# A change to a kernel

A Trainium2 kernel in raw Bass. Each change is traced through the code before it is run; then its result is given, and at the end why.

## The inputs

From the reference program:

~~~python
kernel_name = 'mk_decoder_postln_d1_seqx_r8_9a57c4'
~~~

The reference program's inputs, by name, type and shape:

~~~text
x: float32 [2, 256, 512]
ctx_4096: float32 [2, 512, 512]
L0_attn_ln_w: float32 [512]
L0_attn_ln_b: float32 [512]
L0_attn_Wq: float32 [512, 512]
L0_attn_Wk: float32 [128, 512]
L0_attn_Wv: float32 [128, 512]
L0_attn_Wo: float32 [512, 512]
L0_xattn_x1_scale: float32 [1]
L0_xattn_x1_zp: float32 [1]
L0_xattn_x2_scale: float32 [1]
L0_xattn_x2_zp: float32 [1]
L0_ffn_gate_qweight: int32 [64, 1376]
L0_ffn_gate_scales: float32 [4, 1376]
L0_ffn_gate_qzeros: int32 [4, 172]
L0_ffn_gate_g_idx: int32 [512]
L0_ffn_up_qweight: int32 [64, 1376]
L0_ffn_up_scales: float32 [4, 1376]
L0_ffn_up_qzeros: int32 [4, 172]
L0_ffn_up_g_idx: int32 [512]
L0_ffn_down_qweight: int32 [172, 512]
L0_ffn_down_scales: float32 [10, 512]
L0_ffn_down_qzeros: int32 [10, 64]
L0_ffn_down_g_idx: int32 [1376]
~~~

## The kernel

This version passes the check below. Parts that the changes do not touch are left out, as marked.

~~~python
from contextlib import ExitStack
import concourse.bass as bass
from concourse import mybir
F32, BF16, FP16, I32 = mybir.dt.float32, mybir.dt.bfloat16, mybir.dt.float16, mybir.dt.int32
ALU, ACT, AX = mybir.AluOpType, mybir.ActivationFunctionType, mybir.AxisListType
P = 128
B, S, D = 2, 256, 512
TILES = B * S // P
TPB = S // P
DC = D // P
HEADS, KV, DH = 32, 8, 16
REP = HEADS // KV
QKC = (HEADS + KV) * DH // P
WQ, WK, WV = 0, HEADS * DH, (HEADS + KV) * DH
WALL = (HEADS + 2 * KV) * DH
SET = 8
SETS = HEADS // SET
PAIRS = SET // 2
KROWS = 4 * DH + 2
INTER = 1376
FC = -(-INTER // P)
GU, GD = D // P, INTER // P
MAGIC = 12582912.0
QB = 127.0
LN_EPS = 1e-5
ACT_MIN = 1e-5
PIECES = [(0, 512), (512, 512), (1024, INTER - 1024)]
def fwidth(j):
    return min(P, INTER - j * P)
def down_rows(j):
    if j < 8:
        return j, 8
    if j < 10:
        return 1024 + (j - 8), 2
    return 1280, 1
def gather_units():
    return [("gu", (m, c, p)) for p in range(len(PIECES)) for m in range(2) for c in range(DC)] + \
           [("down", j) for j in range(FC)]
def post_steps(b):
    return [(k, b) for k in ("attn_max", "attn_round", "attn_T", "attn_proj", "attn_ln", "ln_T", "ctx_mm", "ctx_ln", "x2_T")]
LEAD = 6
SLOTS = B * SETS * PAIRS
DOWN_EARLY = 5
DOWN_CUTS = [(0, 4), (4, 8), (8, FC)]
def spread(steps, first, last):
    return [(first + n * (last - first) // len(steps), step) for n, step in enumerate(steps)]
def make_plan():
    plan = [("const", 0), ("wsum", 0), ("ln1", 0), ("xqT", 0), ("xqT", 1), ("wscale", 0), ("ln1", 1), ("xqT", 2), ("xqT", 3),
            ("weights", 0), ("rowscale", 0), ("rowscale", 1), ("indices", 0)]
    plan += [("qk", (b, c)) for b in range(B) for c in (QKC - 1, *range(QKC - 1))] + [("qk_end", 0)]
    plan += [("v", t) for t in range(TILES)] + [("split", 0), ("ints", 0)]
    maxima = [("max", (s, q, pair)) for s in range(B * SETS) for q in range(TPB) for pair in range(PAIRS)]
    def max_steps(first, last):
        out = []
        for kind, (s, q, pair) in maxima[first:last]:
            out.append((kind, (s, q, pair)))
            if pair == PAIRS - 1:
                out.append(("max_end", (s, q)))
                if q == TPB - 1:
                    out.append(("maxT", s))
        return out
    extra = {z: [] for z in range(SLOTS + 1)}
    gather = gather_units()
    gu, down = gather[:6 * 4], gather[6 * 4:]
    half = SLOTS // B
    for z, step in spread(gu, 0, half) + spread(post_steps(0), half + 2, half + 9) + spread(down[:DOWN_EARLY], half, SLOTS):
        extra[z].append(step)
    ffn = [("ffn", (0, j)) for j in range(FC)]
    for z, step in spread(ffn[:6], half + 10, SLOTS):
        extra[z].append(step)
    ffn = ffn[6:]
    down = down[DOWN_EARLY:]
    lead = max_steps(0, 2 * LEAD)
    ctx = [("ctx_prep", (b, c)) for b in range(B) for c in range(2)]
    plan += lead[:4] + ctx[:1] + lead[4:8] + ctx[1:2] + lead[8:12] + [("onehots", 0)] + ctx[2:3] + lead[12:] + ctx[3:] + [("split_end", 0)]
    for z in range(SLOTS):
        ms = max_steps(2 * (z + LEAD), 2 * (z + LEAD) + 2)
        plan += ms[:1] + [("st", (z // 2, z % 2))] + ms[1:]
        e = list(extra[z])
        plan += e[:1]
        if z % 2 == 0 and z >= 2:
            plan += [("pv", z // 2 - 1)]
        if z % PAIRS == 1 and z > PAIRS:
            plan += [("norm", z // PAIRS - 1)]
        plan += e[1:]
        if z in (2, 3):
            plan += [("ctx_sum", z - 2)]
    plan += [("pv", SLOTS // 2 - 1), ("norm", B * SETS - 1)]
    post = post_steps(1)
    fill = ffn + down[:2] + [("down_mm", (0, 0, c)) for c in range(2)] + down[2:4] + [("down_mm", (0, 0, 2)), ("down_out", (0, 0))] + \
        [("down_mm", (0, 1, c)) for c in range(3)] + [("down_out", (0, 1))]
    fill = ffn[:] + [down[0], down[1], down[2], down[3], down[4], down[5]]
    for u in range(TPB):
        fill += [("down_mm", (0, u, c)) for c in range(3)] + [("down_out", (0, u))]
    for n, step in enumerate(post):
        k0, k1 = n * len(fill) // len(post), (n + 1) * len(fill) // len(post)
        plan += [step] + fill[k0:k1]
    plan += [("ffn", (1, j)) for j in range(FC)]
    for u in range(TPB):
        plan += [("down_mm", (1, u, c)) for c in range(3)]
    plan += [("down_out", (1, u)) for u in range(TPB)]
    return plan
def decoder_layer(nc, x, ctx, wT, woT, ln_w, ln_b, qscal, gidx, sc_all, zq_all, qg, qu, qd, cst, shifts, out):
    plan = make_plan()
    with ExitStack() as stack:
        def sb(name, shape, dt):
            return stack.enter_context(nc.sbuf_tensor(name, shape, dt))
        def sem(name):
            return stack.enter_context(nc.semaphore(name))
        state = sb("state", [P, TILES, D], F32)
        gb = sb("gb", [P, 2, D], F32)
# ... lines 112 to 135 left out
        w_gu = sb("w_gu", [P, 2, DC, INTER], F32)
# ... lines 137 to 139 left out
        ctx_raw = w_gu[:, 0, 0:3, :].rearrange("p c n -> p (c n)")[:, 0:B * DC * D].rearrange(
            "p (b c n) -> p b c n", b=B, c=DC)
        qk_halves = w_up_flat[:, 0:(QKC + 1) * 2 * S // 2].bitcast(FP16).rearrange(
            "p (c a t) -> p c a t", a=2, c=QKC + 1)
        packed = [w_gu[:, m, DC - 1, :].bitcast(I32) for m in range(2)]
        packed_down = sb("packed_down", [P, 3, D], I32)
# ... lines 146 to 156 left out
        ones = sb("ones", [P, P], F32)
        ones16 = sb("ones16", [P, P], BF16)
        rowcode = sb("rowcode", [P, 3, P], F32)
        gix = sb("gix", [P, 19], I32)
# ... lines 161 to 171 left out
        recip = sb("recip", [P, 2, 2, PAIRS], F32)
        scal = sb("scal", [P, 4], F32)
        gate_act = trig
        diag = probs_flat[:, 0:TILES * P].rearrange("p (u t) -> p u t", u=TILES)
        w_abs = probs_flat[:, DC * D:2 * DC * D].rearrange("p (c n) -> p c n", c=DC)
        def tmp16(u):
            return tmp[:, u, 0, 0:D // 2].bitcast(BF16)
        magic = small[:, 0:1]
        half_neg = small[:, 1:2]
        top, mid = small[:, 2:3], small[:, 3:4]
        inv_n = small[:, 4:8]
        wsum = small[:, 8:12]
# ... lines 184 to 186 left out
        inv_s = small[:, 24:26]
# ... lines 188 to 190 left out
        st_bank = stack.enter_context(nc.psum_tensor("st_bank", [P, 4, 512], F32))
        dve_bank = [stack.enter_context(nc.psum_tensor(f"dve_bank{i}", [P, 512], F32)) for i in range(2)]
        pv_bank = stack.enter_context(nc.psum_tensor("pv_bank", [P, 512], F32))
        act_bank = stack.enter_context(nc.psum_tensor("act_bank", [P, 512], F32))
        in_x, in_w, in_wo, in_gb, in_cst, in_s = [sem(f"in_x{b}") for b in range(B)], sem("in_w"), sem("in_wo"), sem("in_gb"), sem("in_cst"), sem("in_s")
        in_ctx, in_q, in_sc, in_qd, in_trig = [sem(f"in_ctx{b}") for b in range(B)], sem("in_q"), sem("in_sc"), sem("in_qd"), sem("in_trig")
        dve_step = sem("dve_step")
# ... lines 198 to 201 left out
        abank_full, abank_done = sem("abank_full"), sem("abank_done")
        wsum_ready, wscale_ready, w_scaled = sem("wsum_ready"), sem("wscale_ready"), sem("w_scaled")
        w_ready = sem("w_ready")
        const_ready = sem("const_ready")
# ... lines 206 to 212 left out
        ctx_step, ctx_ready = sem("ctx_step"), sem("ctx_ready")
# ... lines 214 to 225 left out
        centred_ready = sem("centred_ready")
        down_full, down_free = sem("down_full"), sem("down_free")
        out_ready, stored = sem("out_ready"), sem("stored")
        scratch = nc.dram_tensor("qk_scratch", [B, QKC + 1, P, 2, S], FP16, kind="Internal").ap()
# ... lines 230 to 232 left out
        for kind, i in plan:
# ... lines 234 to 236 left out
        def wait_taken(eng, item):
            eng.wait_ge(pair_free[item % 2], item // 2 + 1)
        def wait_exp(eng, n, part):
            wait_taken(eng, st_items["st", (n, part)])
        block = stack.enter_context(nc.Block())
        taken = {}
        n = 0
        for kind, i in plan:
# ... lines 245 to 248 left out
        def unit_size(unit):
            kind, i = unit
            return (P, PIECES[i[2]][1]) if kind == "gu" else (fwidth(i), D)
        class Ring:
            def __init__(self, slots):
                self.n, self.slots = 0, slots
            def fill(self, eng, free):
                if self.n >= self.slots:
                    eng.wait_ge(free, self.n - self.slots + 1)
                self.n += 1
                return (self.n - 1) % self.slots
            def take(self, eng, full):
                self.n += 1
                eng.wait_ge(full, self.n)
                return (self.n - 1) % self.slots
        class Pairs:
            def __init__(self):
                self.n = 0
            def fill(self, pe):
                if self.n >= 2:
                    pe.wait_ge(pair_free[self.n % 2], self.n // 2)
                self.n += 1
                return (self.n - 1) % 2
            def take(self, eng=None):
                self.n += 1
                if eng is not None:
                    eng.wait_ge(pair_full, self.n)
                return (self.n - 1) % 2
        @block.sync
        def _(sp):
# ... lines 279 to 286 left out
            sp.dma_start(trig[:, :, :], cst[:, P:P + 2 * S]).then_inc(in_trig, 16)
            sp.dma_start(scal[:, :], qscal).then_inc(in_s, 16)
            sp.dma_start(shift[:, :], shifts).then_inc(in_s, 16)
            sp.dma_start(gix[:, :], gidx).then_inc(in_s, 16)
            sp.dma_start(zq[96:P, :], zq_all).then_inc(in_sc, 16)
            sp.dma_start(rowcode[:, :, :], cst[:, P + 2 * S:4 * P + 2 * S]).then_inc(in_s, 16)
            halves = 0
            for kind, i in plan:
                if kind == "qk":
                    b, c = i
                    halves += 1
                    sp.wait_ge(halves_ready, halves)
                    n = 2 if c == QKC - 1 else 1
                    sp.dma_start(scratch[b, c:c + n].rearrange("c p a t -> p c (a t)"),
                                 qk_halves[:, c:c + n, :, :].rearrange("p c a t -> p c (a t)")).then_inc(scratch_ready, 16)
                    if halves % QKC == 0:
                        sp.wait_ge(scratch_ready, 16 * halves)
                        for r, a, kc in ((0, 0, QKC - 1), (1, 0, QKC), (2, 1, QKC), (3, 1, QKC - 1)):
                            dst = qk_stack[DH * r:DH * (r + 1), b, :, :]
                            src = scratch[b, :, :, a, :].rearrange("c (j d) t -> d (c j) t", d=DH)
                            sp.dma_start(dst[:, 0:HEADS, :], src[:, 0:HEADS, :]).then_inc(stack_ready[b], 16)
                            sp.dma_start(dst[:, HEADS:, :], src[:, kc * KV:(kc + 1) * KV, :]).then_inc(stack_ready[b], 16)
                if kind == "weights":
                    for b in range(B):
                        sp.dma_start(ctx_raw[:, b, :, :], ctx[:, b, :, :]).then_inc(in_ctx[b], 16)
                if kind == "rowscale" and i == B - 1:
                    sp.wait_ge(w_ready, 2)
# ... lines 314 to 317 left out
                if kind == "maxT":
                    s = i
                    sp.wait_ge(abank_done, taken["maxT", s, s])
                    b, h0 = s // SETS, SET * (s % SETS)
                    for a in range(2):
                        sp.dma_start(qk_stack[4 * DH + a:4 * DH + a + 1, b, h0:h0 + SET, :],
                                     maxT[SET * a:SET * (a + 1), s % 2, :]).then_inc(m_stacked[s % 2], 16)
                if kind == "down_out":
                    b, u = i
                    t = TPB * b + u
                    sp.wait_ge(out_ready, t + 1)
                    sp.dma_start(out.rearrange("b (u p) d -> p (b u) d", p=P)[:, t, :],
                                 state[:, t, :]).then_inc(stored, 16)
            sp.wait_ge(stored, 16 * TILES)
        @block.tensor
        def _(pe):
            ring, aring, pairs = Ring(2), Ring(1), Pairs()
            rows = [0]
            def transpose_rows(k):
                rows[0] += 1
                pe.wait_ge(rowq_ready, rows[0])
                aring.fill(pe, abank_done)
                dst = act_bank[:, 0:D // 2].bitcast(BF16)
                src = tmp16(k)
                for c in range(DC):
                    last = pe.transpose(dst[:, c * P:(c + 1) * P], src[:, c * P:(c + 1) * P], ident16[:, :])
                last.then_inc(abank_full, 1)
            for kind, i in plan:
                if kind == "wscale":
                    pe.wait_ge(wsum_ready, 4)
                    k = ring.fill(pe, bank_free)
                    pe.matmul(dve_bank[k][:, 0:4], ones[:, :], wsum, start=True, stop=True).then_inc(bank_full, 1)
                if kind == "xqT":
                    if i == 0:
                        pe.wait_ge(const_ready, 1)
                    transpose_rows(i % TPB)
                if kind == "rowscale":
                    b = i
                    pe.wait_ge(diag_ready, b + 1)
                    k = ring.fill(pe, bank_free)
                    for u in range(TPB):
                        last = pe.matmul(dve_bank[k][:, u * P:(u + 1) * P], ones[:, :], diag[:, TPB * b + u, :], start=True, stop=True)
                    last.then_inc(bank_full, 1)
                if kind == "qk":
                    b, c = i
                    pe.wait_ge(w_ready, 1)
                    pe.wait_ge(abank_done, taken["xqT", TPB * b + TPB - 1, TPB * b + TPB - 1])
                    k = ring.fill(pe, bank_free)
                    for a, w in enumerate((w_q, w_swap)):
                        for kc in range(DC):
                            last = pe.matmul(dve_bank[k][:, a * S:(a + 1) * S], w[:, kc, c * P:(c + 1) * P],
                                             rowT[:, kc, b * S:(b + 1) * S], start=(kc == 0), stop=(kc == DC - 1))
                    last.then_inc(bank_full, 1)
                if kind == "v":
                    aring.fill(pe, abank_done)
                    for kc in range(DC):
                        last = pe.matmul(act_bank[:, 0:P], rowT[:, kc, i * P:(i + 1) * P], w_q[:, kc, WV:WALL],
                                         start=(kc == 0), stop=(kc == DC - 1))
                    last.then_inc(abank_full, 1)
                if kind == "ctx_sum":
                    pe.wait_ge(ctx_ready, 2 * (i + 1))
                    k = ring.fill(pe, bank_free)
                    for kc in range(DC):
                        last = pe.matmul(dve_bank[k][:, :], ones16[:, :], ctx_q[:, i, kc, :],
                                         start=(kc == 0), stop=(kc == DC - 1))
                    last.then_inc(bank_full, 1)
                if kind == "onehots":
                    pe.wait_ge(onehotT_ready, 1)
                    for n0 in range(0, 19, 8):
                        aring.fill(pe, abank_done)
                        n1 = min(19, n0 + 8)
                        dst = act_bank[:, :].bitcast(BF16)
                        for n in range(n0, n1):
                            last = pe.transpose(dst[:, (n - n0) * P:(n - n0 + 1) * P], onehotT[:, n, :], ident16[:, :])
                        last.then_inc(abank_full, 1)
                if kind == "max":
                    s, q, pair = i
                    b, h0 = s // SETS, SET * (s % SETS)
                    if i == (SETS * b, 0, 0):
                        pe.wait_ge(stack_ready[b], 16 * 8)
                    k = ring.fill(pe, bank_free)
                    for e in range(2):
                        h = h0 + 2 * pair + e
                        last = pe.matmul(dve_bank[k][:, e * S:(e + 1) * S], qk_stack[0:4 * DH, b, h, q * P:(q + 1) * P],
                                         qk_stack[0:4 * DH, b, HEADS + h // REP, :], start=True, stop=True)
                    last.then_inc(bank_full, 1)
                if kind == "maxT":
                    pe.wait_ge(m_ready, TPB * (i + 1))
                    aring.fill(pe, abank_done)
                    dst = act_bank[:, :].bitcast(FP16)
                    for q in range(TPB):
                        last = pe.transpose(dst[0:2 * SET, q * P:(q + 1) * P],
                                            mhalf[:, q, :, :].rearrange("p a h -> p (a h)"), identh[:, :])
                    last.then_inc(abank_full, 1)
                if kind in ("gu", "down"):
                    if kind == "gu":
                        m, c, piece = i
                        n0, nn = PIECES[piece]
                        col, kk = DC * m + c, P
                        if i == (0, 0, 0):
                            pe.wait_ge(abank_done, taken["onehots", 0, 2])
                            pe.wait_ge(srows_ready, 1)
                            pe.wait_ge(z_ready, 1)
                    else:
                        n0, nn, col, kk = 0, D, 2 * DC + i, fwidth(i)
                    zeros, scales = s_rows[96:P, n0:n0 + nn], s_rows[0:96, n0:n0 + nn]
                    if kind == "down":
                        zeros, scales = (s_rows[rows_, 0:8 * P].rearrange("p (v i) -> p v i", i=P)[:, :, 0:D // 8]
                                         for rows_ in (slice(96, P), slice(0, 96)))
                    n = units.index((kind, i))
                    a = pairs.fill(pe)
                    pe.matmul(st_bank[0:kk, 2 * a, 0:nn], onehot[96:P, col, 0:kk], zeros,
                              start=True, stop=False, tile_position=(96, 0))
                    pe.matmul(st_bank[0:kk, 2 * a + 1, 0:nn], onehot[0:96, col, 0:kk], scales, start=True, stop=True)
                    pe.wait_ge(nib_ready, n + 1)
                    pe.matmul(st_bank[0:kk, 2 * a, 0:nn], ident16[0:kk, 0:kk], nib16[0:kk, n % 2, 0:nn],
                              start=False, stop=True).then_inc(pair_full, 1)
                if kind == "st":
                    n, part = i
                    s, kc = n // TPB, n % TPB
                    b, h0 = s // SETS, SET * (s % SETS)
                    if kc == 0 and part == 0:
                        pe.wait_ge(m_stacked[s % 2], 32 * (s // 2 + 1))
                    a = pairs.fill(pe)
                    for e in range(2):
                        h = h0 + 2 * (2 * part + e)
                        last = pe.matmul(st_bank[:, 2 * a + e, :], qk_stack[0:KROWS, b, HEADS + h // REP, kc * P:(kc + 1) * P],
                                         qk_stack[0:KROWS, b, h:h + 2, :], start=True, stop=True)
                    last.then_inc(pair_full, 1)
                if kind == "pv":
# ... lines 448 to 450 left out
                    if n == 0:
                        pe.wait_ge(abank_done, taken["v", TILES - 1, TILES - 1])
                    if kc == 0 and s >= 1:
                        pe.wait_ge(oT_ready, s)
# ... lines 455 to 474 left out
                if kind == "attn_proj":
                    for u in range(TPB):
                        t = TPB * i + u
                        pe.wait_ge(w_ready, 2)
                        pe.wait_ge(abank_done, taken["attn_T", i, u])
                        k = ring.fill(pe, bank_free)
                        for kc in range(DC):
# ... lines 482 to 487 left out
                if kind == "ctx_mm":
                    for u in range(TPB):
                        t = TPB * i + u
                        pe.wait_ge(abank_done, taken["ln_T", i, u])
                        k = ring.fill(pe, bank_free)
                        for kc in range(DC):
                            last = pe.matmul(dve_bank[k][:, 0:1], rowT[:, kc, t * P:(t + 1) * P], ones16[:, 0:1],
                                             start=(kc == 0), stop=(kc == DC - 1))
                        last.then_inc(bank_full, 1)
# ... lines 497 to 501 left out
                if kind == "x2_T":
                    for u in range(TPB):
                        t = TPB * i + u
                        pe.wait_ge(x2_ready, t + 1)
                        aring.fill(pe, abank_done)
                        for c in range(DC):
                            last = pe.transpose(act_bank[:, c * P:(c + 1) * P], state[:, t, c::DC], ident[:, :])
                        last.then_inc(abank_full, 1)
                if kind == "ffn":
                    b, j = i
                    if j == 0:
                        pe.wait_ge(abank_done, taken["x2_T", b, TPB - 1])
                    if j % 4 == 0:
                        pe.wait_ge(wgu_ready, 2 * DC * (j // 4 + 1))
# ... lines 516 to 522 left out
                if kind == "down_mm":
# ... lines 524 to 529 left out
                    if cut == 0 and b == 0:
                        if u == 0:
                            pe.wait_ge(oT_ready, B * SETS)
                        else:
                            pe.wait_ge(down_free, u)
                    if cut == 0 and b > 0:
                        down_k = ring.fill(pe, bank_free)
                    bank = dve_bank[down_k] if b > 0 else pv_bank
                    for j in range(j0, j1):
                        w = fwidth(j)
                        last = pe.matmul(bank[:, :], hT[0:w, j, u * P:(u + 1) * P], w_down[j][0:w, :],
                                         start=(j == 0), stop=(j == FC - 1))
                    if j1 == FC:
                        last.then_inc(bank_full if b > 0 else down_full, 1)
        @block.scalar
        def _(act):
            aring, pairs = Ring(1), Pairs()
            counts = {"norm": 0}
            def scale_rows(src):
                for u in range(TPB):
                    counts["norm"] += 1
                    act.wait_ge(norm_ready, counts["norm"])
                    act.activation(tmp[:, u, 1, :], src(u), ACT.Copy, scale=amax[:, u, 2:3]).then_inc(scaled_ready, 1)
            def evacuate_rows(t):
                aring.take(act, abank_full)
                act.activation(rowT[:, :, t * P:(t + 1) * P],
                               act_bank[:, 0:D // 2].bitcast(BF16).rearrange("p (c t) -> p c t", c=DC),
                               ACT.Copy).then_inc(abank_done, 1)
            def cast(n):
                kk, nn = unit_size(units[n])
                act.wait_ge(unpacked, n + 1)
                if n >= 2:
                    wait_taken(act, st_items[units[n - 2]])
                act.activation(nib16[0:kk, n % 2, 0:nn], nibbles[0:kk, n % 2, 0:nn], ACT.Copy).then_inc(nib_ready, 1)
            for kind, i in plan:
# ... lines 565 to 572 left out
                if kind == "wscale":
                    act.wait_ge(wscale_ready, 1)
                    for n, (a, e) in enumerate(((WQ, WK), (WK, WV), (WV, WALL))):
                        last = act.activation(w_raw[:, :, a:e], w_raw[:, :, a:e], ACT.Copy, scale=wscale[:, n:n + 1])
                    last.then_inc(w_scaled, 1)
                    act.activation(wo_raw, wo_raw, ACT.Copy, scale=wscale[:, 3:4]).then_inc(w_scaled, 1)
                if kind == "ln1":
                    scale_rows(lambda u: tmp[:, u, 0, :])
                if kind == "xqT":
                    evacuate_rows(i)
                if kind == "qk":
                    b, c = i
                    n = qk_steps.index(i)
                    act.wait_ge(turned_ready, n + 1)
                    if b >= 1:
                        act.wait_ge(scratch_ready, 16 * QKC * b)
                    if c == QKC - 1:
                        act.activation(qk_halves[:, c + 1, 1, :], tmp[:, n % 2, 1, 0:S], ACT.Copy)
                    act.activation(qk_halves[:, c, 0, :], tmp[:, n % 2, 1, 0:S], ACT.Copy).then_inc(high_ready, 1)
                if kind == "v":
                    aring.take(act, abank_full)
                    act.wait_ge(vscale_ready, i // TPB + 1)
                    act.wait_ge(v_cleared, 1)
                    act.activation(v_rows[:, i, :, 0:DH], act_bank[:, 0:P].rearrange("p (g d) -> p g d", g=KV),
                                   ACT.Copy, scale=row_s[:, i, 1:2]).then_inc(abank_done, 1)
                if kind == "ctx_prep":
                    b, part = i
                    raw, quantised = (m[:, b, 2 * part:2 * part + 2, :] for m in (ctx_raw, ctx_q))
                    act.wait_ge(in_ctx[b], 16)
                    n = 3 * (2 * b + part)
                    act.wait_ge(const_ready, 2)
                    act.activation(raw, raw, ACT.Relu, scale=inv_s[:, 1:2], bias=scal[:, 3:4]).then_inc(ctx_step, 1)
                    act.wait_ge(ctx_step, n + 1)
                    act.activation(raw, raw, ACT.Identity, bias=magic).then_inc(ctx_step, 1)
                    act.wait_ge(ctx_step, n + 2)
                    act.activation(raw, raw, ACT.Relu, scale=-1.0, bias=top).then_inc(ctx_step, 1)
                    act.wait_ge(ctx_step, n + 3)
                    act.activation(quantised, raw, ACT.Identity, scale=-1.0, bias=mid).then_inc(ctx_ready, 1)
                if kind == "onehots":
                    for n0 in range(0, 19, 8):
                        aring.take(act, abank_full)
                        n1 = min(19, n0 + 8)
                        act.activation(onehot[:, n0:n1, :],
                                       act_bank[:, :].bitcast(BF16).rearrange("p (k r) -> p k r", r=P)[:, 0:n1 - n0, :],
                                       ACT.Copy).then_inc(abank_done, 1)
                if kind == "split":
                    act.wait_ge(in_sc, 32)
                    act.activation(s_rows[0:32, :], s_f32[0:32, :], ACT.Copy).then_inc(s_split, 1)
                    act.activation(s_part[0:96, :], s_f32[0:96, :], ACT.Copy).then_inc(s_split, 1)
                if kind == "split_end":
                    act.wait_ge(s_rest_ready, 1)
                    act.activation(s_rows[32:64, :], s_rest[32:64, :], ACT.Copy).then_inc(s_split, 1)
                    act.activation(s_part[64:96, :], s_rest[64:96, :], ACT.Copy).then_inc(s_split, 1)
                    cast(0)
                if kind in ("gu", "down"):
                    n = units.index((kind, i))
                    kk, nn = unit_size(units[n])
                    a = pairs.take(act)
                    act.activation(nib16[0:kk, n % 2, 0:nn], st_bank[0:kk, 2 * a, 0:nn], ACT.Copy).then_inc(centred_ready, 1)
                    if n + 1 < len(units):
                        cast(n + 1)
                if kind == "maxT":
                    s = i
                    aring.take(act, abank_full)
                    if s >= 2:
                        act.wait_ge(m_stacked[s % 2], 32 * (s // 2))
                    act.activation(maxT[:, s % 2, :], act_bank[0:2 * SET, 0:S // 2].bitcast(FP16), ACT.Copy).then_inc(abank_done, 1)
                if kind == "st":
                    n, part = i
                    if n >= 2 and part == 0:
                        act.wait_ge(probs_used, n - 1)
                    a = pairs.take(act)
                    act.activation(probs[:, n % 2, part * 4 * S:(part + 1) * 4 * S],
                                   st_bank[:, 2 * a:2 * a + 2, :].rearrange("p a n -> p (a n)"),
                                   ACT.Exp).then_inc(pair_free[a], 1)
# ... lines 648 to 658 left out
                if kind == "x2_T":
                    for u in range(TPB):
                        t = TPB * i + u
                        aring.take(act, abank_full)
                        act.activation(x2T[:, :, t * P:(t + 1) * P],
                                       act_bank[:, :].rearrange("p (c t) -> p c t", c=DC), ACT.Copy).then_inc(abank_done, 1)
                if kind == "ffn":
                    b, j = i
# ... lines 667 to 671 left out
                    act.activation(gate_act[0:w, n % 2, :], st_bank[0:w, 2 * a, 0:S], ACT.Tanh,
                                   scale=0.5).then_inc(tanh_ready, 1)
        @block.gpsimd
        def _(pool):
            n = 0
            steps = [0]
            def done(ins):
                steps[0] += 1
                ins.then_inc(pool_step, 1)
                pool.wait_ge(pool_step, steps[0])
# ... lines 682 to 684 left out
            pool.wait_ge(v_cleared, 1)
            pool.wait_ge(const_ready, 1)
            for kind, i in plan:
                if kind in ("ln1", "attn_proj", "ctx_mm") or (kind == "down_out"):
                    for u in range(1 if kind == "down_out" else TPB):
                        u = i[1] if kind == "down_out" else u
                        n += 1
                        pool.wait_ge(var_ready, n)
                        pool.tensor_tensor(rstd[:, u:u + 1], mv[:, u, 2:3], half_neg, ALU.pow).then_inc(rstd_ready, 1)
                        pool.wait_ge(rstd_ready, n)
                if kind == "indices":
# ... lines 696 to 704 left out
                    for k in range(19):
                        done(pool.tensor_scalar(onehotT[:, k, :], rowcode[:, 0 if k < DC else 1 if k < 2 * DC else 2, :],
                                                f[:, 0, k:k + 1], None, ALU.is_equal))
                    pool.sem_inc(onehotT_ready, 1)
# ... lines 709 to 726 left out
        def _(dve):
            ring = Ring(2)
            steps, lns, scaled = [0], [0], [0]
            def link(*instructions):
                for ins in instructions:
                    steps[0] += 1
                    ins.then_inc(dve_step, 1)
                dve.wait_ge(dve_step, steps[0])
            def statistics(tiles):
                link(*[dve.bn_stats(stats[:, t % TPB, 0:6], state[:, t, :]) for t in tiles])
                link(*[dve.bn_aggr(mv[:, t % TPB, 0:2], stats[:, t % TPB, 0:6]) for t in tiles])
                for t in tiles:
                    dve.tensor_scalar(mv[:, t % TPB, 2:3], mv[:, t % TPB, 1:2], LN_EPS, None, ALU.add).then_inc(var_ready, 1)
                lns[0] += len(tiles)
            def normalise(tiles):
                dve.wait_ge(rstd_ready, lns[0])
                link(*[dve.tensor_scalar(state[:, t, :], state[:, t, :], mv[:, t % TPB, 0:1], rstd[:, t % TPB:t % TPB + 1],
                                         ALU.subtract, ALU.mult) for t in tiles])
            def unpack(n):
                kind, i = units[n]
                kk, nn = unit_size(units[n])
                if kind == "gu":
                    m, c, piece = i
                    n0 = PIECES[piece][0]
                    src, amount = packed[m][:, n0:n0 + nn], 4 * c
                else:
                    part = 0 if i < 8 else 1 if i < 10 else 2
                    src, amount = packed_down[0:kk, part, :], 4 * (i - (0, 8, 10)[part])
                dve.tensor_scalar(nibbles[0:kk, n % 2, 0:nn], src, amount, 15, ALU.logical_shift_right,
                                  ALU.bitwise_and).then_inc(unpacked, 1)
            def quantise_rows(tiles, src):
                link(*[dve.tensor_reduce(amax[:, u, 0:1], src(u), AX.X, ALU.max, apply_absolute_value=True) for u in range(TPB)])
                link(*[dve.tensor_scalar(row_s[:, t, 0:1], amax[:, u, 0:1], ACT_MIN, 1.0 / QB, ALU.max, ALU.mult)
                       for u, t in enumerate(tiles)])
            for kind, i in plan:
# ... lines 762 to 769 left out
                if kind == "wscale":
# ... lines 771 to 782 left out
                    dve.scalar_tensor_tensor(out=ss_off12, in0=ss_off1, scalar=float(D), in1=off2,
                                             op0=ALU.mult, op1=ALU.mult).then_inc(const_ready, 1)
                if kind == "weights":
                    for b in range(B):
# ... lines 787 to 799 left out
                if kind == "ln1":
# ... lines 801 to 805 left out
                    if b >= 1:
                        dve.wait_ge(abank_done, taken["xqT", TPB * b - 1, TPB * b - 1])
                    link(*[dve.scalar_tensor_tensor(out=tmp[:, u, 1, :], in0=state[:, t, :], scalar=mv[:, u, 0:1],
                                                    in1=gb[:, 0, :], op0=ALU.subtract, op1=ALU.mult)
# ... lines 810 to 823 left out
                if kind == "rowscale":
# ... lines 825 to 829 left out
                    dve.sem_inc(bank_free, 1)
                if kind in ("qk", "qk_end"):
                    n = qk_steps.index(i) if kind == "qk" else len(qk_steps)
                    if kind == "qk":
                        b, c = i
                        k = ring.take(dve, bank_full)
                        fold = k_fold if c == QKC - 1 else wmean[:, 0:1]
                        rot = tmp[:, n % 2, 0, :]
                        dve.scalar_tensor_tensor(out=rot, in0=dve_bank[k][:, :], scalar=fold,
                                                 in1=trig_s[:, b, :, :].rearrange("p a t -> p (a t)"),
                                                 op0=ALU.mult, op1=ALU.mult).then_inc(bank_free, 1)
                    if n >= 1:
                        _, c = qk_steps[n - 1]
                        dve.wait_ge(high_ready, n)
                        low = [dve.tensor_tensor(qk_halves[:, c, 1, :], tmp[:, (n - 1) % 2, 1, 0:S], qk_halves[:, c, 0, :],
                                                 ALU.subtract)]
                        if c == QKC - 1:
                            low.append(dve.tensor_tensor(qk_halves[:, c + 1, 0, :], tmp[:, (n - 1) % 2, 1, 0:S],
                                                         qk_halves[:, c, 0, :], ALU.subtract))
                        for ins in low[:-1]:
                            link(ins)
                        low[-1].then_inc(halves_ready, 1)
                    if kind == "qk":
                        dve.wait_ge(bank_free, ring.n)
                        if n >= 2:
                            dve.wait_ge(halves_ready, n - 1)
                        dve.tensor_tensor(tmp[:, n % 2, 1, 0:S], rot[:, 0:S], rot[:, S:2 * S], ALU.add).then_inc(turned_ready, 1)
                if kind == "ctx_sum":
                    b = i
                    if b == 0:
                        dve.wait_ge(halves_ready, len(qk_steps))
                    k = ring.take(dve, bank_full)
                    dve.tensor_scalar(corr[:, b, :], dve_bank[k][:, :], ss_off1, ss_off12, ALU.mult, ALU.add).then_inc(bank_free, 1)
                if kind == "ints":
                    dve.wait_ge(in_sc, 32)
                    link(*[dve.tensor_scalar(z_int[96:P, j, :], zq[96:P, :], 4 * j, 15, ALU.logical_shift_right,
                                             ALU.bitwise_and) for j in range(8)])
                    dve.sem_inc(z_ints_ready, 1)
                    dve.wait_ge(in_q, 32)
                    dve.wait_ge(in_qd, 16)
                    link(*[dve.tensor_scalar(packed[m], packed[m], shift[:, 0:1], None, ALU.logical_shift_right) for m in range(2)],
                         dve.tensor_scalar(packed_down[:, 1, :], packed_down[:, 1, :], shift[:, 1:2], None, ALU.logical_shift_right),
                         dve.tensor_scalar(packed_down[:, 2, :], packed_down[:, 2, :], shift[:, 2:3], None, ALU.logical_shift_right))
                if kind == "split_end":
                    unpack(0)
                    unpack(1)
                    dve.wait_ge(scratch_ready, 16 * QKC * B)
                    dve.wait_ge(ctx_ready, 2 * B)
                    dve.wait_ge(abank_done, taken["onehots", 0, 2])
                if kind == "max":
                    s, q, pair = i
                    k = ring.take(dve, bank_full)
                    dve.tensor_reduce(mrow[:, q, 0, 2 * pair:2 * pair + 2],
                                      dve_bank[k][:, :].rearrange("p (e k) -> p e k", e=2), AX.X, ALU.max).then_inc(bank_free, 1)
                if kind == "max_end":
                    s, q = i
                    dve.wait_ge(bank_free, ring.n)
                    if s >= 1:
                        dve.wait_ge(abank_done, taken["maxT", s - 1, s - 1])
                    link(dve.tensor_copy(mhalf[:, q, 0, :], mrow[:, q, 0, :]))
                    dve.tensor_tensor(mhalf[:, q, 1, :], mrow[:, q, 0, :], mhalf[:, q, 0, :], ALU.subtract).then_inc(m_ready, 1)
                    dve.wait_ge(m_ready, TPB * s + q + 1)
                if kind in ("gu", "down"):
                    n = units.index((kind, i))
                    kk, nn = unit_size(units[n])
                    if kind == "gu":
                        m, c, piece = i
                        dst = w_gu[:, m, c, PIECES[piece][0]:PIECES[piece][0] + nn]
                    else:
                        dst = w_down[i][0:kk, :]
                    if kind == "down" and i == DOWN_EARLY:
                        wait_exp(dve, SLOTS // 2 - 1, 0)
                        wait_exp(dve, SLOTS // 2 - 1, 1)
                    item = st_items[kind, i]
                    a = item % 2
                    dve.wait_ge(centred_ready, n + 1)
                    link(dve.tensor_tensor(dst, nib16[0:kk, n % 2, 0:nn], st_bank[0:kk, 2 * a + 1, 0:nn], ALU.mult))
                    dve.sem_inc(pair_free[a], 1)
                    dve.sem_inc(wgu_ready if kind == "gu" else wd_ready, 1)
                    if n + 2 < len(units):
                        unpack(n + 2)
                if kind == "norm":
                    s = i
                    b, h0 = s // SETS, SET * (s % SETS)
                    k = ring.take(dve, bank_full)
                    o = dve_bank[k][:, :].rearrange("p (q e r d) -> p q e r d", q=TPB, e=2, r=PAIRS)
                    link(*[dve.reciprocal(recip[:, q, :, :], o[:, q, :, :, DH]) for q in range(TPB)])
                    pieces = []
                    for q in range(TPB):
                        dst = attn[:, q, :].rearrange("p (r e d) -> p e r d", e=2, d=DH)[:, :, h0 // 2:h0 // 2 + PAIRS, :]
                        pieces.append(dve.tensor_tensor(dst, o[:, q, :, :, 0:DH],
                                                        recip[:, q, :, :].unsqueeze(3).to_broadcast([P, 2, PAIRS, DH]), ALU.mult))
# ... lines 922 to 944 left out
                if kind == "attn_ln":
                    tiles = range(TPB * b, TPB * b + TPB)
                    normalise(tiles)
                    link(*[dve.tensor_scalar(tmp[:, u, 1, :], state[:, t, :], inv_s[:, 0:1], scal[:, 1:2], ALU.mult, ALU.add)
                           for u, t in enumerate(tiles)])
                    link(*[dve.tensor_scalar(tmp[:, u, 1, :], tmp[:, u, 1, :], 0.0, 255.0, ALU.max, ALU.min) for u in range(TPB)])
# ... lines 951 to 983 left out
                if kind == "down_out":
                    b, u = i
                    t = TPB * b + u
                    if b == 0:
                        dve.wait_ge(down_full, u + 1)
                        src, freed = pv_bank, down_free
                    else:
                        src, freed = dve_bank[ring.take(dve, bank_full)], bank_free
                    row = state[:, t, :].rearrange("p (i v) -> p v i", v=8)
                    dve.tensor_tensor(row, row, src[:, :].rearrange("p (v i) -> p v i", v=8), ALU.add).then_inc(freed, 1)
                    dve.wait_ge(freed, u + 1 if b == 0 else ring.n)
                    statistics([t])
                    normalise([t])
                    dve.sem_inc(out_ready, 1)
def kernel(**inputs):
# ... lines 999 to 1002 left out
    def pack(m):
        return np.ascontiguousarray(m.reshape(-1, P, m.shape[1]).transpose(1, 0, 2))
    part = np.arange(P)
# ... lines 1006 to 1057 left out
    args = [nc.dram_tensor(n, v.shape, mybir.dt.from_np(v.dtype), kind="ExternalInput").ap() for n, v in arrays.items()]
    out = nc.dram_tensor("out", (B, S, D), F32, kind="ExternalOutput").ap()
# ... lines 1060 to 1063 left out
~~~

## The check

Each version is built for the chip and then run in the instruction-level simulator with its race detector on. The run must end, and the outputs must be finite and agree with the reference within bounds. A version can fail by a data race, a semaphore race, a deadlock, NaN or inf, wrong values, a read of memory that it has not written, or a refusal by the build. The simulator fills memory that was never written with NaN and refuses most reads of bytes that still belong to an earlier tile.

## Change 1, to the kernel above

~~~diff
--- before.py
+++ after.py
@@ -44,10 +44,19 @@
 DOWN_CUTS = [(0, 4), (4, 8), (8, FC)]
 def spread(steps, first, last):
     return [(first + n * (last - first) // len(steps), step) for n, step in enumerate(steps)]
+def W(n):
+    return [("warm", n)] if n else []
 def make_plan():
     plan = [("const", 0), ("wsum", 0), ("ln1", 0), ("xqT", 0), ("xqT", 1), ("wscale", 0), ("ln1", 1), ("xqT", 2), ("xqT", 3),
             ("weights", 0), ("rowscale", 0), ("rowscale", 1), ("indices", 0)]
-    plan += [("qk", (b, c)) for b in range(B) for c in (QKC - 1, *range(QKC - 1))] + [("qk_end", 0)]
+    ctx = [("ctx_op", (b, part, k)) for b in range(B) for part in range(2) for k in range(4)]
+    for b in range(B):
+        for c in (QKC - 1, *range(QKC - 1)):
+            plan += [("qk", (b, c))]
+            if (b, c) != (0, QKC - 1):
+                plan += ctx[:1]
+                ctx = ctx[1:]
+    plan += [("qk_end", 0)]
     plan += [("v", t) for t in range(TILES)] + [("split", 0), ("ints", 0)]
     maxima = [("max", (s, q, pair)) for s in range(B * SETS) for q in range(TPB) for pair in range(PAIRS)]
     def max_steps(first, last):
@@ -71,20 +80,22 @@
     ffn = ffn[6:]
     down = down[DOWN_EARLY:]
     lead = max_steps(0, 2 * LEAD)
-    ctx = [("ctx_prep", (b, c)) for b in range(B) for c in range(2)]
-    plan += lead[:4] + ctx[:1] + lead[4:8] + ctx[1:2] + lead[8:12] + [("onehots", 0)] + ctx[2:3] + lead[12:] + ctx[3:] + [("split_end", 0)]
+    plan += lead[:3] + [("onehots", 0)] + lead[3:6] + [("split_end", 0)] + lead[6:]
     for z in range(SLOTS):
         ms = max_steps(2 * (z + LEAD), 2 * (z + LEAD) + 2)
-        plan += ms[:1] + [("st", (z // 2, z % 2))] + ms[1:]
+        plan += ms[:1] + [("st", (z // 2, z % 2))] + W(3) + ms[1:] + W(2)
         e = list(extra[z])
-        plan += e[:1]
+        plan += e[:1] + W(2)
         if z % 2 == 0 and z >= 2:
             plan += [("pv", z // 2 - 1)]
         if z % PAIRS == 1 and z > PAIRS:
             plan += [("norm", z // PAIRS - 1)]
-        plan += e[1:]
-        if z in (2, 3):
-            plan += [("ctx_sum", z - 2)]
+        plan += e[1:] + W(2)
+        if z < 7:
+            plan += ctx[:1]
+            ctx = ctx[1:]
+        if z in (8, 9):
+            plan += [("ctx_sum", z - 8)]
     plan += [("pv", SLOTS // 2 - 1), ("norm", B * SETS - 1)]
     post = post_steps(1)
     fill = ffn + down[:2] + [("down_mm", (0, 0, c)) for c in range(2)] + down[2:4] + [("down_mm", (0, 0, 2)), ("down_out", (0, 0))] + \
@@ -343,6 +354,10 @@
                     last = pe.transpose(dst[:, c * P:(c + 1) * P], src[:, c * P:(c + 1) * P], ident16[:, :])
                 last.then_inc(abank_full, 1)
             for kind, i in plan:
+                if kind == "warm":
+                    pe.wait_ge(abank_done, aring.n)
+                    for _ in range(i):
+                        pe.matmul(act_bank[:, 0:P], ones16[:, :], ones16[:, :], start=True, stop=True)
                 if kind == "wscale":
                     pe.wait_ge(wsum_ready, 4)
                     k = ring.fill(pe, bank_free)
@@ -595,19 +610,22 @@
                     act.wait_ge(v_cleared, 1)
                     act.activation(v_rows[:, i, :, 0:DH], act_bank[:, 0:P].rearrange("p (g d) -> p g d", g=KV),
                                    ACT.Copy, scale=row_s[:, i, 1:2]).then_inc(abank_done, 1)
-                if kind == "ctx_prep":
-                    b, part = i
+                if kind == "ctx_op":
+                    b, part, k = i
                     raw, quantised = (m[:, b, 2 * part:2 * part + 2, :] for m in (ctx_raw, ctx_q))
-                    act.wait_ge(in_ctx[b], 16)
-                    n = 3 * (2 * b + part)
-                    act.wait_ge(const_ready, 2)
-                    act.activation(raw, raw, ACT.Relu, scale=inv_s[:, 1:2], bias=scal[:, 3:4]).then_inc(ctx_step, 1)
-                    act.wait_ge(ctx_step, n + 1)
-                    act.activation(raw, raw, ACT.Identity, bias=magic).then_inc(ctx_step, 1)
-                    act.wait_ge(ctx_step, n + 2)
-                    act.activation(raw, raw, ACT.Relu, scale=-1.0, bias=top).then_inc(ctx_step, 1)
-                    act.wait_ge(ctx_step, n + 3)
-                    act.activation(quantised, raw, ACT.Identity, scale=-1.0, bias=mid).then_inc(ctx_ready, 1)
+                    if k == 0:
+                        act.wait_ge(in_ctx[b], 16)
+                        act.wait_ge(const_ready, 2)
+                    else:
+                        act.wait_ge(ctx_step, 3 * (2 * b + part) + k)
+                    if k == 0:
+                        act.activation(raw, raw, ACT.Relu, scale=inv_s[:, 1:2], bias=scal[:, 3:4]).then_inc(ctx_step, 1)
+                    if k == 1:
+                        act.activation(raw, raw, ACT.Identity, bias=magic).then_inc(ctx_step, 1)
+                    if k == 2:
+                        act.activation(raw, raw, ACT.Relu, scale=-1.0, bias=top).then_inc(ctx_step, 1)
+                    if k == 3:
+                        act.activation(quantised, raw, ACT.Identity, scale=-1.0, bias=mid).then_inc(ctx_ready, 1)
                 if kind == "onehots":
                     for n0 in range(0, 19, 8):
                         aring.take(act, abank_full)
@@ -874,7 +892,6 @@
                     unpack(0)
                     unpack(1)
                     dve.wait_ge(scratch_ready, 16 * QKC * B)
-                    dve.wait_ge(ctx_ready, 2 * B)
                     dve.wait_ge(abank_done, taken["onehots", 0, 2])
                 if kind == "max":
                     s, q, pair = i
~~~

### Trace

1. The diff, hunk by hunk.
   - `W(n)` adds `("warm", n)` steps.
   - `make_plan` splits the context work into 16 `ctx_op` steps. Some go between the `qk` steps and the rest after the slots `z < 7`. They touch `ctx_raw`, `ctx_q`, `ctx_step`, `ctx_ready`.
   - `onehots` and `split_end` move earlier in the lead. `ctx_sum` moves from z = 2, 3 to z = 8, 9.
   - PE gains the warm matmuls: they read `ones16`, write `act_bank[:, 0:P]`, and wait on `abank_done`.
   - ACT runs one of four activations per `ctx_op` instead of all four in `ctx_prep`.
   - DVE loses `dve.wait_ge(ctx_ready, 2 * B)` in `split_end`.

2. Count of `ctx_op`. `QKC = 40 * 16 // 128 = 5`, so there are 10 `qk` steps, and all but the first take one op: ops 0 to 8. Slots z = 0 to 6 take seven more: ops 9 to 15. All 16 are emitted. Op 8 is (1,0,0), op 9 at z = 0 is (1,0,1), op 10 at z = 1 is (1,0,2), op 11 at z = 2 is (1,0,3), op 12 at z = 3 is (1,1,0), and op 15 at z = 6 is (1,1,3).

3. `ctx_step` values. Op k > 0 waits for `3 * (2 * b + part) + k`. For (0,0): 1, 2, 3. For (0,1), k = 1: 4, after three increments from part 0 and one from its own k = 0. For (1,0): 7, 8, 9. For (1,1): 10, 11, 12. All increments come from ACT in that order, so the chain is sound. `ctx_sum` 0 needs `ctx_ready` 2, from op 7, and `ctx_sum` 1 needs 4, from op 15 at z = 6; z = 8 and 9 lie behind both. No cycle there.

4. Warm matmuls: can they overwrite a bank that ACT still reads? `pe.wait_ge(abank_done, aring.n)` makes PE wait until every fill so far has been evacuated. With `Ring(1)` the next fill waits for the same count, already met, and its real matmuls or transposes follow the warm ones on PE. The Trainium skill says that matmuls start and complete in program order, so the later `abank_full` covers them. `start=True` with fp32 output over 128 columns fits one bank, and no accumulation group is open in `act_bank` between steps. Operands are bf16 in SBUF, which is legal. The definition and fill of `ones16` are left out; it is also read by `ctx_sum`.

5. Can the warm wait deadlock? The ACT evacuation of a fill needs plan steps before it, plus SP's `m_stacked`, itself fed by an earlier evacuation, and for `v` the pool's `v_cleared`, raised before the pool's plan loop. A warm step stands after the fill in the plan. No loop is closed.

6. Moved `onehots`: `lead[:3]` is three maxima, then `onehots`, then a max, a `max_end` and a max, then `split_end`. PE waits for `onehotT_ready` from the pool, whose `indices` step comes earlier. DVE waits for `abank_done` at `taken["onehots", 0, 2]` in `split_end`, a fill PE issues before it. `cast(0)` on ACT waits for `unpacked` 1, and DVE issues `unpack(0)` before its waits. The orders agree. Aliases of `ctx_q`, `onehot` and `nibbles` are in lines left out.

7. The removed `ctx_ready` wait: what did it protect? `ctx_raw = w_gu[:, 0, 0:3, :]` flattened, columns 0 to 4095 of 4128. The `gu` step writes `dst = w_gu[:, m, c, ...]`. In flat columns, `ctx_raw` (b, part) occupies: (0,0) 0–1023, (0,1) 1024–2047, (1,0) 2048–3071, (1,1) 3072–4095.

8. Where do the `gu` steps fall? `spread(gu, 0, 16)` over 24 units gives z = n * 16 // 24. Unit 0 (0,0,0) is at z = 0, unit 1 (0,1,0) at z = 0, unit 2 (0,2,0) at z = 1, units 3 and 4 at z = 2. With c stride 1376, unit 0 writes 0–511, unit 1 writes 1376–1887, unit 2 writes 2752–3263.

9. Units 0 and 1: do they hit unfinished context? They lie in b = 0, whose ops 0 to 7 ran on ACT in the `qk` phase. DVE waits for `centred_ready` 1 and 2, which ACT increments on later activations, and the skill gives ACT a strict FIFO queue. These two writes come after the b = 0 work.

10. Unit 2 at z = 1. The plan there is max, st, warm, max, warm, `gu` (0,2,0), warm, then `ctx_op` (1,0,2). DVE does `dve.wait_ge(centred_ready, 3)` and then writes columns 2752–3263. ACT increments `centred_ready` to 3 in its `gu` step and, after `cast(3)`, issues op 10, which reads and writes `raw` columns 2048–3071. The overlap is 2752–3071: 320 fp32 columns on every partition.

11. Does anything order op 10 against that DVE write? Op 10 waits only for `ctx_step` 8, an ACT increment. `cast(3)` between them waits for `unpacked` 4, which DVE issues after unit 1, before unit 2's multiply, and for the `pair_free` count of unit 1. Neither covers unit 2's multiply. In the other direction, DVE's `centred_ready` 3 precedes op 10. So the DVE write and the ACT read-modify-write have no edge between them. The two engines may touch the bytes together.

12. Later slots. Op 12 at z = 3 first reads the raw context of (1,1), columns 3072–4095, after unit 2 has been released to write 3072–3263. The context there can already be replaced by dequantised weights, and the ACT in-place writes can in turn destroy weights in `w_gu`. Even on a lucky schedule the values would be wrong, so this is no harmless overlap. `packed[m]` at c = 3 starts at column 4128, outside `ctx_raw`.

13. Weighing: counts, warm matmuls and the moved steps close on the printed lines. The dropped `ctx_ready` wait leaves unit 2's multiply into `w_gu` unordered with `ctx_op` (1,0,2) on the aliased bytes, on every schedule. Wrong values would follow, but the race detector should meet the unordered pair first. The forecast is a data race in SBUF between DVE and ACT.

Verdict before the run: it fails with a data race (chance of passing: 3 in 100).

### Result

The version failed with a data race.

~~~text
RaceCondition: Single-core race (core 0)
WRITE(w_gu) without proper synchronization with prior op WRITE(w_gu) which is Activation instruction #61, but this WRITE is only synchronized with Activation instructions through #59.
Prior Instruction I-1959 : ACT Activation wait:S[ctx_step]>=8 out=[dt.float32@w_gu_set+2048:[[11008, 128], [1, 1024]]] in=[dt.float32@w_gu_set+2048:[[11008, 128], [1, 1024]], dt.float32@small_set+2:[[64, 128], [1, 1]], -1, 0] func=ActivationFunctionType.Relu  update:S[ctx_step]++1
Current Instruction I-2756 : DVE TensorTensor wait:S[centred_ready]>=3 out=[dt.float32@w_gu_set+2752:[[11008, 128], [1, 512]]] in=[dt.bfloat16@nib16_set:[[1024, 128], [1, 512]], dt.float32@st_bank_set+512:[[2048, 128], [1, 512]]] op=AluOpType.mult  update:S[dve_step]++1
~~~

## Trying a fix

Steps 10 and 11 found it: I-1959 (#61, `ctx_step` 8) is op (1,0,2), I-2756 unit 2's multiply. A restored wait alone would deadlock: DVE would wait for ops behind its own slots. Ops 9 to 15 must precede `split_end`, and its `ctx_ready` wait must return.

~~~diff
--- before.py
+++ after.py
@@ -81,5 +81,5 @@
     down = down[DOWN_EARLY:]
     lead = max_steps(0, 2 * LEAD)
-    plan += lead[:3] + [("onehots", 0)] + lead[3:6] + [("split_end", 0)] + lead[6:]
+    plan += lead[:3] + [("onehots", 0)] + lead[3:6] + ctx + [("split_end", 0)] + lead[6:]
     for z in range(SLOTS):
         ms = max_steps(2 * (z + LEAD), 2 * (z + LEAD) + 2)
@@ -92,7 +92,4 @@
             plan += [("norm", z // PAIRS - 1)]
         plan += e[1:] + W(2)
-        if z < 7:
-            plan += ctx[:1]
-            ctx = ctx[1:]
         if z in (8, 9):
             plan += [("ctx_sum", z - 8)]
@@ -893,4 +890,5 @@
                     unpack(1)
                     dve.wait_ge(scratch_ready, 16 * QKC * B)
+                    dve.wait_ge(ctx_ready, 2 * B)
                     dve.wait_ge(abank_done, taken["onehots", 0, 2])
                 if kind == "max":
~~~

All four `ctx_ready` increments now precede `split_end` on ACT, and DVE counts them before any `gu` write. Ops 9 to 15 need only `ctx_step`, `const_ready` and `in_ctx[1]`, so the wait closes no loop. The nine ops in the `qk` phase and the warm matmuls stay. The remaining risk is a hidden second fault: `ctx_sum` still reads `ctx_q` at z = 8 and 9, whose aliases are left out. Chance of passing: 84 in 100.

The patched version passed the check.

The run confirms moving ops 9 to 15 and keeping the warm steps; it was not run on a chip. The patch cures the fault but adds more order than needed. "must return" is false on the printed lines: the moved ops precede `centred_ready` 1 on ACT, which already covers the `gu` writes. A version without the wait was not run. In `split_end` the wait also holds back the maxima of `lead[6:]`. "must precede" is too strong: units 0 and 1 do not touch the bytes of b = 1, so it is enough that the seven ops come before the `gu` step of unit 2 on ACT. What is given up is running those seven ops among the slots.

## Why change 1 failed

The deciding rule comes from the message and the code: overlapping accesses of two engines, at least one of them a write, need a semaphore between them. The Trainium skill's overview says the engines are ordered only through semaphores. Before the change, every `ctx_prep` preceded `split_end`, whose `ctx_ready` wait guarded the bytes.

A chip would be harmed (not run): `cast(4)` needs `unpacked` 5, issued after unit 2's multiply, so `ctx_op` (1, 1, 0) at z = 3 certainly reads weights in columns 3072 to 3263.

The trace in hindsight. The forecast was right, and by the true cause. Steps 7, 8, 10 and 11 decided it.

Step 10 is false in "The plan there is max, st, warm, max, warm": maxima 14 and 15 end set 1, so `max_end` and `maxT` stand after the second max. Neither orders the pair.

Step 4 is false in saying that the definition of `ones16` is left out: `ones16 = sb("ones16", [P, P], BF16)` is printed, and only its fill is not. Step 6 left some aliases open. The patched version keeps the warm steps, the early `onehots` and the later `ctx_sum`, and passes, so the check finds no fault in them there. No second fault showed.

To carry over. When a change moves work on a buffer that shares bytes with another, or removes a wait that guarded those bytes, list for each overlapping range the last access through the old name and the first through the new one. Where two engines make them and one is a write, find the semaphore edge between them.
